# A change to a kernel

A Trainium2 kernel in raw Bass. Each change is traced through the code before it is run; then its result is given, and at the end why.

## The inputs

The reference program's inputs, by name, type and shape:

~~~text
x: float32 [8, 128, 128]
cond_512: float32 [8, 64]
L0_cond_W_dec: float32 [64, 3870]
L0_cond_b_dec: float32 [3870]
L0_cond_V: float32 [30, 128]
L0_ffn_q_w: float32 [128, 128]
L0_ffn_q_b: float32 [128]
L0_ffn_k_w: float32 [128, 64]
L0_ffn_k_b: float32 [64]
L0_ffn_v_w: float32 [128, 64]
L0_ffn_v_b: float32 [64]
L0_ffn_o_w: float32 [128, 128]
L0_ffn_o_b: float32 [128]
L0_ffn_router_w: float32 [128, 8]
L0_ffn_router_b: float32 [8]
L0_ffn_w1: float32 [8, 128, 256]
L0_ffn_b1: float32 [8, 256]
L0_ffn_w2: float32 [8, 256, 128]
L0_ffn_b2: float32 [8, 128]
L1_cond_k_aff_w: float32 [128, 64]
L1_cond_k_aff_b: float32 [128]
L1_cond_k_w: float32 [128, 128]
L1_cond_k_b: float32 [128]
L1_cond_o_aff_w: float32 [128, 64]
L1_cond_o_aff_b: float32 [128]
L1_cond_o_w: float32 [128, 128]
L1_cond_o_b: float32 [128]
L1_ffn_router_w: float32 [8, 128]
L1_ffn_w1: float32 [8, 128, 512]
L1_ffn_w2: float32 [8, 512, 128]
~~~

## The kernel

This version passes the check below. Parts that the changes do not touch are left out, as marked.

~~~python
from contextlib import ExitStack
import concourse.bass as bass
from concourse import mybir
BATCH, SEQ, D = 8, 128, 128
TOK = BATCH * SEQ
HALF = 512
HALVES = TOK // HALF
PER_HALF = HALF // SEQ
COND = 64
RANK = 30
HEADS, KPH = 16, 4
GROUPS = HEADS // 4
E = 8
CHUNKS = (256 // 128, 512 // 128)
H1, D1 = 16, D // 16
NEAR = H1 // 2 + 1
MOE_SCALE = 0.3
DEMOD_EPS = 1e-8
TOP_EPS = 1e-8
F32 = mybir.dt.float32
FR = mybir.dt.float32r
F16 = mybir.dt.float16
ALU = mybir.AluOpType
ACT = mybir.ActivationFunctionType
AX = mybir.AxisListType
def columns(*fields):
    at, found = 0, {}
    for name, width in fields:
        found[name] = (at, at + width)
        at += width
    return found, at
ROWS = 32
COND_AT, COND_W = columns(("cond", ROWS), ("ubias", 128), ("kaff", D), ("oaff", D), ("wdec", ROWS * D))
QKV = 3 * HEADS * KPH
PROJ_AT, PROJ_W = columns(("vt", 128), ("w", QKV), ("bias", QKV), ("one", 1), ("mq", 1), ("mk", 1), ("vrep", 128), ("ident", 128), ("spread", 128))
CONST_AT, CONST_W = columns(
    ("ident", 128), ("wk", D), ("wk_t", D), ("wo_t", D), ("kb", D), ("ow", D), ("rw0", E), ("rw1", E),
    ("rb", BATCH * E), ("rank", BATCH * E), ("b1", E * CHUNKS[0]), ("ob0", 1), ("ob1", 1))
JOBS = [(layer, e, half) for layer in range(2) for e in range(E) for half in range(HALVES)]
CHUNK_LIST = [(j, fc) for j, (layer, _, _) in enumerate(JOBS) for fc in range(CHUNKS[layer])]
FIRST_CHUNK = {j: c for c, (j, fc) in enumerate(CHUNK_LIST) if fc == 0}
# ... lines 42 to 50 stand in the diff
LAG = 2
def program(nc, cond_pack, proj_pack, x_t, const_pack, sel_pack, w_layer0, w_layer1, out):
    with ExitStack() as ctx:
        def sb(name, shape, dt=F32):
            return ctx.enter_context(nc.sbuf_tensor(name, shape, dt))
        def sem(name):
            return ctx.enter_context(nc.semaphore(name))
        bank = [ctx.enter_context(nc.psum_tensor(f"bank{i}", [128, 512], F32)) for i in range(8)]
        early = sb("early", [128, COND_W])
        condp = early[0:COND + 1, :]
        ao = early[:, 0:TOK]
        projp = sb("projp", [128, PROJ_W])
        g = sb("g", [128, 3, 512])
        cbs = sb("cbs", [128, 2, 512])
        xT = sb("xT", [128, TOK])
        const = sb("const", [128, CONST_W])
        selp = sb("selp", [16, E * 128 + 128])
        raw = sb("raw", [128, 2, 1024])
        def C(name):
            a, b = CONST_AT[name]
            return const[:, a:b]
        def PP(name):
            a, b = PROJ_AT[name]
            return projp[:, a:b]
        def CP(name):
# ... lines 76 to 80 left out
        sel = sb("sel", [16, E * 128], FR)
        probs = sb("probs", [128, 2, 4, 512])
        urows = probs[:, 0, 0:2, :].rearrange("p a b -> p (a b)")
        urep = sb("urep", [128, BATCH, 4, ROWS])
# ... lines 85 to 95 left out
        av = sb("av", [128, 2, SEQ])
        rz = sb("rz", [128, SEQ])
        newton = sb("newton", [128, SEQ])
        xhs = sb("xhs", [128, TOK])
        mo = sb("mo", [128, TOK])
        mo_hi = sb("mo_hi", [128, TOK], FR)
        mo_lo = sb("mo_lo", [128, TOK], FR)
        w_hi = sb("w_hi", [128, 3 * 1024], FR)
        w_lo = sb("w_lo", [128, 3 * 1024], FR)
        g_hi = sb("g_hi", [128, 3, 512], FR)
        g_lo = sb("g_lo", [128, 3, 512], FR)
        weighted = sb("weighted", [128, 2, 512])
        acc = xT
        x1 = sb("x1", [128, TOK])
        rt = sb("rt", [128, 8, BATCH, E])
        rs = sb("rs", [128, 8, BATCH, 1])
        parts = sb("parts", [128, BATCH, 2 * E], FR)
        comb_t = sb("comb_t", [16, HALVES, HALF], FR)
        style = sb("style", [128, 2, BATCH])
        style2 = sb("style2", [128, 2, BATCH])
        wsq = sb("wsq", [128, 2, D])
        demod_step = sb("demod_step", [128, 2 * BATCH])
        demod = sb("demod", [128, 2, BATCH])
        wmod = sb("wmod", [128, BATCH, D])
        kx2 = val[:, 0:4, :].rearrange("p a b -> p (a b)").rearrange("p (b c) -> p b c", b=BATCH)
        gram = val[:, 4:6, :].rearrange("p t (s h) -> p t s h", s=H1)
# ... lines 122 to 128 stand in the diff
            a = t[:, ...] if not isinstance(t, bass.AP) else t
            return bass.AP(tensor=a.tensor, offset=a.offset + first, ap=[list(a.ap[0]), *[list(x) for x in dims]])
        def u_copy(blk, n):
            return (urep[:, :, blk, :].rearrange("p b (c k) -> p b c k", c=4)[:, :, :, 4 * n:4 * n + 4],
                    view(bank[4 + n], 0, [[1, BATCH], [32, 4], [128, 4]]))
        ld_proj, ld_cond, ld_x, ld_const = sem("ld_proj"), sem("ld_cond"), sem("ld_x"), sem("ld_const")
        ld_w = [sem("ld_w_even"), sem("ld_w_odd")]
        stored = sem("stored")
        zeros_made, consts_made, sel_done = sem("zeros_made"), sem("consts_made"), sem("sel_done")
        wstack_mm, wstack_done = sem("wstack_mm"), sem("wstack_done")
        u_mm, u_rows, u_tr, u_done, u_copied = sem("u_mm"), sem("u_rows"), sem("u_tr"), sem("u_done"), sem("u_copied")
        style_mm, ubias_done, style_done = sem("style_mm"), sem("ubias_done"), sem("style_done")
        demod_mm, demod_log, demod_read, demod_done, diag_done = (
            sem("demod_mm"), sem("demod_log"), sem("demod_read"), sem("demod_done"), sem("diag_done"))
        wmod_mm, wmod_done, wsq_done = sem("wmod_mm"), sem("wmod_done"), sem("wsq_done")
        val_zero, val_clear, av_read, sums_mm = sem("val_zero"), sem("val_clear"), sem("av_read"), sem("sums_mm")
        t_mm, t_hi, t_done = sem("t_mm"), sem("t_hi"), sem("t_done")
        proj_mm, k_hi, k_done, v_done, hs_done = sem("proj_mm"), sem("k_hi"), sem("k_done"), sem("v_done"), sem("hs_done")
        q_mm, q_hi, s1_mm, mx_done = sem("q_mm"), sem("q_hi"), sem("s1_mm"), sem("mx_done")
        negm_mm, q_done, s2_mm, exp_done = sem("negm_mm"), sem("q_done"), sem("s2_mm"), sem("exp_done")
# ... lines 149 to 156 stand in the diff
            sem("cb_mm"), sem("cb_read"), sem("weighted_done"), sem("acc_done"), sem("x1_done"))
        kx_dup, far_sum = sem("kx_dup"), sem("far_sum")
        kx_mm, kx_done, sub_done, soft_exp, a_done, prod_near, prod_far = (
            sem("kx_mm"), sem("kx_done"), sem("sub_done"), sem("soft_exp"), sem("a_done"), sem("prod_near"), sem("prod_far"))
        att_mm, att_read = sem("att_mm"), sem("att_read")
        dve_chain, pool_chain = sem("dve_chain"), sem("pool_chain")
        block = ctx.enter_context(nc.Block())
        def weight_slot(k):
            return 512 * (k % 6) if k < E else 1024 * ((k - E + 1) % 3)
        def slot_free(k):
            if k < E:
                return k - 6 if k >= 6 else None
            return {0: 3, 1: 5, 2: 7}.get(k - E, k - 3)
        UNITS = [(kind, half, i) for half in range(HALVES)
                 for kind, n in (("k", GROUPS), ("v", half), ("hs", 1)) for i in range(n)]
        PROJ_BANKS = [3, 4, 5, 6, 7]
        def unit_free(u):
            kind = UNITS[u][0]
            n = sum(1 for x in UNITS[:u + 1] if x[0] == kind)
            return {"k": k_done, "v": v_done, "hs": hs_done}[kind], n
        @block.sync
        def _(sp):
            sp.dma_start(condp, cond_pack[:]).then_inc(ld_cond, 16)
            sp.dma_start(projp[:], proj_pack[:]).then_inc(ld_proj, 16)
            sp.dma_start(xT[:], x_t[:]).then_inc(ld_x, 16)
# ... lines 182 to 190 left out
            for half in range(HALVES):
                sp.wait_ge(acc_done, 2 * JOBS_PER_LAYER - HALVES + half + 1)
                sp.dma_start(out[:, half * HALF:(half + 1) * HALF],
                             x1[:, half * HALF:(half + 1) * HALF]).then_inc(stored, 16)
            sp.wait_ge(stored, 16 * HALVES)
        @block.tensor
        def _(pe):
            def mm(dst, lhs, rhs, start=True, stop=True, **kw):
                return nc.tensor.matmul(dst, lhs, rhs, start=start, stop=stop, **kw)
            def keep_warm(n, free_bank):
                for _ in range(n):
                    mm(free_bank[:], zeros[:, 0:128], zeros[:])
            pe.wait_ge(zeros_made, 1)
            keep_warm(WARM_UP, bank[7])
            pe.wait_ge(ld_cond, 16)
            a = COND_AT["wdec"][0]
            for n in range(2):
                for c in range(4):
                    m = mm(bank[1 + n][32 * c:32 * c + 32, :], CP("cond"),
# ... lines 210 to 212 left out
            mm(bank[0][:, 0:8], CP("ubias"), cond)
            mm(bank[0][:, 8:16], CP("kaff"), cond)
            mm(bank[0][:, 16:24], CP("oaff"), cond).then_inc(style_mm, 1)
            pe.wait_ge(ld_proj, 16)
            mm(bank[3][:, 0:QKV], PP("vt"), PP("w")).then_inc(wstack_mm, 1)
# ... lines 218 to 224 left out
            for b in range(BATCH):
                m = mm(bank[1 + b // PER_HALF][:, SEQ * (b % PER_HALF):SEQ * (b % PER_HALF + 1)],
                       urep[:, b, :, :].rearrange("p a b -> p (a b)"), xT[:, SEQ * b:SEQ * (b + 1)])
                if b % PER_HALF == PER_HALF - 1:
                    m.then_inc(t_mm, 1)
            pe.wait_ge(wstack_done, 1)
            for u, (kind, half, i) in enumerate(UNITS):
# ... lines 232 to 237 left out
                if kind == "k":
                    m = mm(dst[:], wst[:, 1, 128 * i:128 * (i + 1)], ts[:, tokens])
                elif kind == "v":
                    for b in range(BATCH):
                        m = mm(dst[:, 64 * b:64 * (b + 1)], ts[:, SEQ * b:SEQ * (b + 1)], wc[:, 128:192])
                else:
                    m = mm(dst[:], vst[:], ts[:, tokens])
# ... lines 245 to 247 left out
            for w in range(2):
                m = mm(bank[0][:, 32 + 8 * w:40 + 8 * w], wsq[:, w, :], style2[:, w, :])
            m.then_inc(demod_mm, 1)
            def queries(b):
                if b >= 2:
                    pe.wait_ge(q_done, b - 1)
                for G in range(GROUPS):
                    m = mm(bank[1 + b % 2][:, 128 * G:128 * (G + 1)], wst[:, 0, 128 * G:128 * (G + 1)],
                           ts[:, SEQ * b:SEQ * (b + 1)], start=G == 0, stop=False, skip_group_check=True)
                m.then_inc(q_mm, 1)
            def first_scores(b, r):
# ... lines 259 to 261 left out
                for G in range(GROUPS):
                    m = mm(bank[3 + r][:, 128 * G:128 * (G + 1)], hi16[rows, b % 2, 128 * G:128 * (G + 1)],
                           kop[rows, G, SEQ * b:SEQ * (b + 1)], tile_position=(32 * r, 0))
# ... lines 265 to 271 left out
            def minus_max(b):
                pe.wait_ge(mx_done, 4 * (b + 1))
                for G in range(GROUPS):
                    m = mm(bank[1 + b % 2][:, 128 * G:128 * (G + 1)], negm[:, b % 2, G, :], ident16[:],
                           start=False, stop=G == GROUPS - 1, skip_group_check=True)
                m.then_inc(negm_mm, 1)
            def sums(b, G):
                cols = slice(128 * G, 128 * (G + 1))
                for r in range(4):
                    h = 4 * G + r
                    m = mm(bank[7][32 * r:32 * r + 32, 0:SEQ], val[:, b, 32 * h:32 * h + 32],
# ... lines 283 to 286 left out
            def spread_sums(b):
# ... lines 288 to 290 left out
                mm(bank[0][:, 0:SEQ], PP("spread"), av[:, b % 2, :]).then_inc(sums_mm, 1)
            def output_projection(b):
                pe.wait_ge(ao_done, b + 1)
                pe.wait_ge(ld_const, 32)
                mm(bank[7][:, 0:SEQ], C("ow"), ao[:, SEQ * b:SEQ * (b + 1)]).then_inc(mo_mm, 1)
            def logits(layer, t):
                pe.wait_ge(mo_done, layer * BATCH + t + 1)
                m = mm(bank[LOGIT_BANK[layer]][:, E * t:E * (t + 1)], mo[:, SEQ * t:SEQ * (t + 1)], C(f"rw{layer}"))
# ... lines 299 to 301 left out
            for b in range(BATCH):
# ... lines 303 to 305 left out
                for r in range(4):
                    rows = slice(32 * r, 32 * r + 32)
                    for G in range(GROUPS):
                        m = mm(bank[3 + r][:, 128 * G:128 * (G + 1)], kop[rows, G, SEQ * b:SEQ * (b + 1)],
                               qop[rows, b % 2, 128 * G:128 * (G + 1)], tile_position=(32 * r, 0))
                    m.then_inc(s2_mm, 1)
                if b == 1:
                    pe.wait_ge(demod_done, 1)
                if b >= 1:
                    spread_sums(b - 1)
                if b >= 2:
                    output_projection(b - 2)
                if b + 1 < BATCH:
                    pe.wait_ge(q_hi, b + 2)
                    for r in range(4):
                        first_scores(b + 1, r)
                if b == 0:
                    pe.wait_ge(v_done, 1)
                if b >= 2:
                    pe.wait_ge(mo_done, b - 1)
                pe.wait_ge(exp_done, 4 * (b + 1))
                for G in range(GROUPS):
                    sums(b, G)
                    if b + 1 < BATCH and G == MAX_AFTER:
                        minus_max(b + 1)
            for t in range(BATCH - 2):
                logits(0, t)
            spread_sums(BATCH - 1)
            output_projection(BATCH - 2)
            logits(0, BATCH - 2)
# ... lines 336 to 355 stand in the diff
            def first_product(c):
                j, fc = CHUNK_LIST[c]
# ... lines 358 to 366 stand in the diff
                tokens = slice(half * HALF, (half + 1) * HALF)
                at = slots(k, fc, 1)
                dst = bank[1 + c % 3][:]
                mm(dst, w_hi[:, at], mo_hi[:, tokens], stop=False)
                mm(dst, w_hi[:, at], mo_lo[:, tokens], start=False, stop=False)
                mm(dst, w_lo[:, at], mo_hi[:, tokens], start=False).then_inc(h_mm, 1)
            def second_product(c):
                j, fc = CHUNK_LIST[c]
# ... lines 375 to 380 stand in the diff
                at = slots(k, n + fc, 1)
                dst = bank[(4, 7)[j % 2]][:]
                mm(dst, w_hi[:, at], g_hi[:, c % 3, :], start=fc == 0, stop=False)
                mm(dst, w_hi[:, at], g_lo[:, c % 3, :], start=False, stop=False)
# ... lines 385 to 411 stand in the diff
                m.then_inc(kx_mm, 1)
            def output(b):
                pe.wait_ge(att_read, b + 1)
                if b >= 2:
                    pe.wait_ge(mo_done, BATCH + b - 1)
                mm(bank[5 + b % 2][:, 0:SEQ], C("wo_t"), att_t[:, b % 2, :]).then_inc(mo_mm, 1)
            for b in range(BATCH):
                if b >= 2:
                    pe.wait_ge(att_read, b - 1)
                pe.wait_ge(far_sum, b + 1)
                for s in FAR_LEFT + NEAR_SLOTS:
                    if s == NEAR_SLOTS[0]:
                        pe.wait_ge(prod_near, b + 1)
                    m = mm(bank[3 + b % 2][:, 0:128], prod[:, b % 2, 128 * s:128 * (s + 1)], C("ident"),
                           start=s == FAR_LEFT[0], stop=s == NEAR_SLOTS[-1])
                m.then_inc(att_mm, 1)
                if b >= 1:
                    output(b - 1)
                if b >= 2:
                    logits(1, b - 2)
# ... lines 432 to 438 stand in the diff
            def activate(dst, src, func, **kw):
                return nc.scalar.activation(dst, src, func, **kw)
            nc.scalar.preload_act_table_set("natural_log_exp_and_others")
            act.wait_ge(u_mm, 2)
            activate(urows[:, 512:1024], bank[2][:], ACT.Copy).then_inc(u_rows, 1)
            act.wait_ge(u_tr, 8)
            for blk in range(4):
                ins = activate(*u_copy(blk, 1), ACT.Copy)
            ins.then_inc(u_copied, 1)
            act.wait_ge(ubias_done, 1)
            for b in range(BATCH):
                if b % PER_HALF == 0:
                    act.wait_ge(t_mm, b // PER_HALF + 1)
                activate(ts[:, SEQ * b:SEQ * (b + 1)],
                         bank[1 + b // PER_HALF][:, SEQ * (b % PER_HALF):SEQ * (b % PER_HALF + 1)],
                         ACT.Identity, bias=ubias[:, b:b + 1]).then_inc(t_hi, 1)
            nk = 0
            for u, (kind, half, i) in enumerate(UNITS):
                src = bank[PROJ_BANKS[u % len(PROJ_BANKS)]][:]
                if kind == "hs":
                    continue
                act.wait_ge(proj_mm, u + 1)
                if kind == "k":
                    if nk >= 2:
                        act.wait_ge(k_done, nk - 1)
                    activate(hi16[:, nk % 2, :], src, ACT.Copy).then_inc(k_hi, 1)
                    nk += 1
                else:
                    act.wait_ge(val_clear, 1)
                    for G in range(GROUPS):
                        ins = activate(view(val[:], (128 + KPH) * G, [[512, BATCH], [32, 4], [1, KPH]]),
                                       view(src, 4 * KPH * G, [[HEADS * KPH, BATCH], [KPH, 4], [1, KPH]]), ACT.Copy)
                    ins.then_inc(v_done, 1)
            def query_parts(b):
                act.wait_ge(q_mm, b + 1)
                if b < 2:
                    act.wait_ge(k_done, GROUPS * HALVES)
                else:
                    act.wait_ge(q_done, b - 1)
                activate(hi16[:, b % 2, :], bank[1 + b % 2][:], ACT.Copy).then_inc(q_hi, 1)
            def first_output(b):
                act.wait_ge(mo_mm, b + 1)
                activate(mo[:, SEQ * b:SEQ * (b + 1)], bank[7][:, 0:SEQ], ACT.Identity, bias=C("ob0")).then_inc(mo_done, 1)
            def read_values(b):
# ... lines 483 to 485 left out
                activate(av[:, b % 2, :], bank[7][:, 0:SEQ], ACT.Copy).then_inc(av_read, 1)
            def inverse_sums(b):
# ... lines 488 to 490 left out
                activate(rz[:], bank[0][:, 0:SEQ], ACT.Ln).then_inc(log_done, 1)
                act.wait_ge(log_done, b + 1)
                activate(rz[:], rz[:], ACT.Exp, scale=-1.0).then_inc(inv_done, 1)
# ... lines 494 to 496 left out
            activate(flat, bank[0][:, 32:48], ACT.Ln, bias=eps[:]).then_inc(demod_log, 1)
            act.wait_ge(demod_log, 1)
            activate(flat, flat, ACT.Exp, scale=-0.5).then_inc(demod_read, 1)
            for b in range(BATCH):
                if b + 1 < BATCH:
                    query_parts(b + 1)
                if b >= 1:
                    read_values(b - 1)
                for r in range(4):
                    act.wait_ge(s2_mm, 4 * b + r + 1)
                    if b >= 2 and r == 0:
                        act.wait_ge(av_mm, b - 1)
                    activate(probs[:, b % 2, r, :], bank[3 + r][:], ACT.Exp,
                             scale=float(KPH) ** -0.5).then_inc(exp_done, 1)
                if b >= 2:
                    first_output(b - 2)
                if b >= 1:
                    inverse_sums(b - 1)
            read_values(BATCH - 1)
            inverse_sums(BATCH - 1)
            first_output(BATCH - 2)
            def soft(q):
                act.wait_ge(sub_done, q + 1)
                pair = amat[:, q % 2, :, :, :].rearrange("p t s h -> p (t s h)")
                activate(pair, pair, ACT.Exp, scale=float(D1) ** -0.5).then_inc(soft_exp, 1)
            def block_output(b):
                act.wait_ge(mo_mm, BATCH + b + 1)
                activate(mo[:, SEQ * b:SEQ * (b + 1)], bank[5 + b % 2][:, 0:SEQ],
                         ACT.Identity, scale=demod[:, 1, b:b + 1], bias=C("ob1")).then_inc(mo_done, 1)
# ... lines 526 to 534 stand in the diff
                    _, e, half = JOBS[j]
                    act.wait_ge(h_mm, c + 1)
                    if c >= 3:
                        act.wait_ge(lo_done, c - 2)
                    a = CONST_AT["b1"][0] + CHUNKS[0] * e + fc
                    bias = dict(bias=const[:, a:a + 1]) if layer == 0 else {}
                    activate(g[:, c % 3, :], bank[1 + c % 3][:], ACT.Gelu, **bias).then_inc(gelu_done, 1)
# ... lines 542 to 560 stand in the diff
                rows = kx2[:, half * PER_HALF:(half + 1) * PER_HALF, :]
                activate(rows[:, :, 128:256], rows[:, :, 0:128], ACT.Copy).then_inc(kx_dup, 1)
                if half == 0:
                    soft(0)
            for b in range(BATCH):
                if b % 2 == 0 and b + 2 < BATCH:
                    soft(b // 2 + 1)
                act.wait_ge(att_mm, b + 1)
                if b >= 2:
                    act.wait_ge(mo_mm, BATCH + b - 1)
                activate(att_t[:, b % 2, :], bank[3 + b % 2][:, 0:128], ACT.Copy,
                         scale=style[:, 1, b:b + 1]).then_inc(att_read, 1)
                if b >= 1:
# ... lines 574 to 581 stand in the diff
            v = nc.vector
            linked = [0]
            def link(ins):
                ins.then_inc(dve_chain, 1)
                linked[0] += 1
                dve.wait_ge(dve_chain, linked[0])
            v.memset(zeros[:], 0.0).then_inc(zeros_made, 1)
            v.memset(negm[:], 0.0)
            v.memset(eps[:], DEMOD_EPS)
            link(v.memset(wst[:].bitcast(F32), 0.0))
            dve.wait_ge(u_mm, 1)
            v.tensor_copy(urows[:, 0:512], bank[1][:]).then_inc(u_rows, 1)
            dve.wait_ge(ld_proj, 16)
            dve.wait_ge(wstack_mm, 1)
            link(v.tensor_tensor(wfull[:], bank[3][:, 0:QKV], PP("bias"), ALU.add))
            v.tensor_copy(ident16[:], PP("ident")).then_inc(consts_made, 1)
            dve.wait_ge(u_tr, 8)
            for blk in range(4):
                ins = v.tensor_copy(*u_copy(blk, 0))
            ins.then_inc(u_done, 1)
            dve.wait_ge(style_mm, 1)
            v.tensor_copy(ubias[:], bank[0][:, 0:8]).then_inc(ubias_done, 1)
            link(v.tensor_copy(style[:].rearrange("p w b -> p (w b)"), bank[0][:, 8:24]))
            v.tensor_tensor(style2[:], style[:], style[:], ALU.mult).then_inc(style_done, 1)
            v.tensor_copy(wc[:], wfull[:])
            link(v.tensor_copy(vst[:], PP("vrep")))
            for rows in (slice(32, 64), slice(96, 128)):
                v.tensor_tensor(vst[rows, :], PP("vrep")[rows, :], vst[rows, :].bitcast(F32), ALU.subtract)
                ins = v.tensor_tensor(wc[rows, :], wfull[rows, :], wc[rows, :].bitcast(F32), ALU.subtract)
            link(ins)
# ... lines 612 to 615 left out
            for b in range(BATCH):
                dve.wait_ge(t_hi, PER_HALF * (b // PER_HALF + 1))
                cols = slice(SEQ * b, SEQ * (b + 1))
                ins = v.scalar_tensor_tensor(
                    ts[64:128, cols], bank[1 + b // PER_HALF][64:128, SEQ * (b % PER_HALF):SEQ * (b % PER_HALF + 1)],
                    ubias[64:128, b:b + 1], ts[64:128, cols].bitcast(F32), ALU.add, ALU.subtract)
                if b % PER_HALF == PER_HALF - 1:
                    ins.then_inc(t_done, 1)
            nk = 0
            for u, (kind, half, i) in enumerate(UNITS):
                src = bank[PROJ_BANKS[u % len(PROJ_BANKS)]][:]
                tokens = slice(half * HALF, (half + 1) * HALF)
                if kind == "k":
                    nk += 1
                    dve.wait_ge(k_hi, nk)
                    v.scalar_tensor_tensor(kop[:, i, tokens], hi16[:, (nk - 1) % 2, :], PP("mk"), src,
                                           ALU.mult, ALU.add).then_inc(k_done, 1)
                elif kind == "hs":
                    dve.wait_ge(proj_mm, u + 1)
                    v.tensor_tensor(xhs[:, tokens], src, xT[:, tokens], ALU.add).then_inc(hs_done, 1)
            def normalise(b):
                dve.wait_ge(inv_done, b + 1)
                link(v.tensor_tensor(newton[:], bank[0][:, 0:SEQ], rz[:], ALU.mult))
                link(v.scalar_tensor_tensor(newton[:], newton[:], 2.0, rz[:], ALU.subtract, ALU.mult))
                v.scalar_tensor_tensor(ao[:, SEQ * b:SEQ * (b + 1)], av[:, b % 2, :], -1.0, newton[:],
                                       ALU.mult, ALU.mult).then_inc(ao_done, 1)
            def split_output(layer, half):
                tokens = slice(half * HALF, (half + 1) * HALF)
                dve.wait_ge(mo_done, layer * BATCH + PER_HALF * (half + 1))
                link(v.tensor_copy(mo_hi[:, tokens], mo[:, tokens]))
                v.tensor_tensor(mo_lo[:, tokens], mo[:, tokens], mo_hi[:, tokens].bitcast(F32),
                                ALU.subtract).then_inc(mo_split, 1)
            def demodulation():
                flat = demod[:].rearrange("p w b -> p (w b)")
                dve.wait_ge(demod_read, 1)
                link(v.tensor_tensor(demod_step[:], flat, flat, ALU.mult))
                link(v.scalar_tensor_tensor(demod_step[:], bank[0][:, 32:48], DEMOD_EPS, demod_step[:], ALU.add, ALU.mult))
                link(v.tensor_scalar(demod_step[:], demod_step[:], -0.5, 1.5, ALU.mult, ALU.add))
                v.tensor_tensor(flat, flat, demod_step[:], ALU.mult).then_inc(demod_done, 1)
                dve.wait_ge(demod_done, 1)
                for b in range(BATCH):
                    ins = v.tensor_scalar(diag[:, b, :], PP("ident"), demod[:, 0, b:b + 1], None, ALU.mult)
                ins.then_inc(diag_done, 1)
            for b in range(BATCH):
                for r in range(4):
                    dve.wait_ge(s1_mm, 4 * b + r + 1)
                    if b >= 2 and r == 0:
                        dve.wait_ge(negm_mm, b - 1)
                    v.tensor_reduce(negm[:, b % 2, :, 32 * r + 16:32 * r + 17],
                                    bank[3 + r][:].rearrange("p (g t) -> p g t", g=GROUPS),
                                    AX.X, ALU.max, negate=True).then_inc(mx_done, 1)
                dve.wait_ge(negm_mm, b + 1)
                dve.wait_ge(q_hi, b + 1)
                v.scalar_tensor_tensor(qop[:, b % 2, :], hi16[:, b % 2, :], PP("mq"), bank[1 + b % 2][:],
# ... lines 670 to 682 stand in the diff
                top, inv, most, second, total = (rs[:, i, :, :] for i in (0, 1, 2, 3, 4))
                src = bank[LOGIT_BANK[layer]][:, 0:BATCH * E].rearrange("p (t e) -> p t e", t=BATCH)
                rank = C("rank").rearrange("p (t e) -> p t e", t=BATCH)
                def pick(dst, values, largest):
                    link(v.tensor_tensor(key, values, largest.to_broadcast(wide), ALU.is_equal))
                    link(v.tensor_tensor(key, key, rank, ALU.mult))
                    link(v.tensor_reduce(most, key, AX.X, ALU.max))
                    link(v.tensor_tensor(dst, key, most.to_broadcast(wide), ALU.is_equal))
                dve.wait_ge(rt_mm, layer + 1)
                if layer == 0:
                    link(v.tensor_tensor(logits, src, C("rb").rearrange("p (t e) -> p t e", t=BATCH), ALU.add))
                else:
                    link(v.tensor_copy(logits, src))
                link(v.tensor_reduce(top, logits, AX.X, ALU.max))
# ... lines 697 to 720 stand in the diff
                if j >= 2:
# ... lines 722 to 746 stand in the diff
                tokens = slice(half * HALF, (half + 1) * HALF)
                dve.wait_ge(acc_done, JOBS_PER_LAYER - HALVES + half + 1)
                v.scalar_tensor_tensor(x1[:, tokens], acc[:, tokens], MOE_SCALE, xhs[:, tokens],
                                       ALU.mult, ALU.add).then_inc(x1_done, 1)
            def keys(half):
                dve.wait_ge(kx_mm, half + 1)
                v.tensor_tensor(kx2[:, half * PER_HALF:(half + 1) * PER_HALF, 0:128],
                                bank[1 + half][:].rearrange("p (t c) -> p t c", t=PER_HALF),
                                view(C("kb"), 0, [[0, PER_HALF], [1, 128]]), ALU.add).then_inc(kx_done, 1)
            def mark(ins):
                ins.then_inc(dve_chain, 1)
                linked[0] += 1
                return linked[0]
            def head_products(q):
                pair = kx2[:, 2 * q:2 * q + 2, :]
                dve.wait_ge(kx_dup, q // 2 + 1)
                return mark(v.tensor_tensor(dots.rearrange("p (t s c) -> p t s c", t=2, s=NEAR),
                                            view(pair, 0, [[256, 2], [0, NEAR], [1, 128]]),
                                            view(pair, 0, [[256, 2], [D1, NEAR], [1, 128]]), ALU.mult))
            def near_scores(q, done):
                dve.wait_ge(dve_chain, done)
                return mark(v.tensor_reduce(gram[:, :, 0:NEAR, 0:H1],
                                            dots.rearrange("p (t s h d) -> p t s h d", t=2, s=NEAR, h=H1), AX.X, ALU.add))
            def double_heads(q, done):
# ... lines 771 to 776 left out
            def maxima(q, done):
                dve.wait_ge(dve_chain, done)
                return mark(v.tensor_reduce(small[:, q % 2, 0, :, :], gram[:, :, :, 0:H1].rearrange("p t s h -> p t h s"),
                                            AX.X, ALU.max))
            def less_maximum(q, done):
# ... lines 782 to 784 left out
                v.tensor_tensor(amat[:, q % 2, :, :, :], gram[:, :, :, 0:H1],
                                view(small[:, q % 2, 0, :, :], 0, [[H1, 2], [0, H1], [1, H1]]),
                                ALU.subtract).then_inc(sub_done, 1)
            def exponentials_sum(q):
                dve.wait_ge(soft_exp, q + 1)
                return mark(v.tensor_reduce(small[:, q % 2, 1, :, :], amat[:, q % 2, :, :, :].rearrange("p t s h -> p t h s"),
                                            AX.X, ALU.add))
# ... lines 792 to 831 left out
            split_output(1, 0)
# ... lines 833 to 835 left out
        def _(pool):
# ... lines 837 to 840 left out
            def split_weights(k):
# ... lines 842 to 845 left out
                if slot_free(k) is not None:
                    pool.wait_ge(y_mm, END_CHUNK[slot_free(k) * HALVES + HALVES - 1])
# ... lines 848 to 850 left out
                p.tensor_tensor(w_lo[:, at], raw[:, k % 2, 0:width], w_hi[:, at].bitcast(F32),
                                ALU.subtract).then_inc(w_done, 1)
            def accumulate(j):
                layer, _, half = JOBS[j]
                total = acc if layer == 0 else x1
                tokens = slice(half * HALF, (half + 1) * HALF)
                pool.wait_ge(weighted_done, j + 1)
                if j >= 1:
                    pool.wait_ge(acc_done, j)
                p.tensor_tensor(total[:, tokens], total[:, tokens], weighted[:, j % 2, :], ALU.add).then_inc(acc_done, 1)
            def layer_of_experts(layer):
                for e in range(E):
# ... lines 863 to 867 left out
                    for half in range(HALVES):
                        accumulate(k * HALVES + half)
            for k in range(6):
                split_weights(k)
                if k == 0:
                    pool.wait_ge(ld_const, 32)
                    for w, name in enumerate(("wk_t", "wo_t")):
                        p.tensor_tensor(wsq[:, w, :], C(name), C(name), ALU.mult).then_inc(wsq_done, 1)
            pool.wait_ge(acc_init, HALVES)
            layer_of_experts(0)
            split_weights(E + 1)
            for b in range(BATCH):
# ... lines 880 to 888 left out
                first, second = (prod[:, i, 128 * n:128 * (n + 3)] for n in (NEAR, NEAR + 3))
                p.tensor_tensor(first, first, second, ALU.add).then_inc(far_sum, 1)
            pool.wait_ge(kx_mm, HALVES)
            layer_of_experts(1)
def kernel(**inputs):
# ... lines 894 to 942 left out
    sel = np.zeros((2, E, E, 128), f32)
    for e in range(E):
        sel[:, e, e] = 1.0
    sel_pack = np.concatenate([sel.reshape(16, E * 128), np.tile(t["L0_ffn_b2"], (2, 1))], 1)
# ... lines 947 to 964 left out
    return np.ascontiguousarray(r.results[0]["out_t"].T).reshape(BATCH, SEQ, D)
~~~

## The check

Each version is built for the chip and then run in the instruction-level simulator with its race detector on. The run must end, and the outputs must be finite and agree with the reference within bounds. A version can fail by a data race, a semaphore race, a deadlock, NaN or inf, wrong values, a read of memory that it has not written, or a refusal by the build. The simulator fills memory that was never written with NaN and refuses most reads of bytes that still belong to an earlier tile. The race detector takes semaphore waits and drains, with what follows from them, as order. Queue order serves between TensorE's matmuls and transposes, except in the row-tile case below; on another engine it does not order a compute instruction's write after an earlier compute instruction's read, whatever the distance. It also counts as data races, when nothing orders them, two engines on one PSUM bank and 32-partition quadrant, reads included; two matmuls from different row tiles of one tiling mode into one bank and quadrant; and two Pool instructions in which different Q7 cores both read or both write the same 16 partitions, the cores being counted from each operand's start partition. A wait on an engine's compute instruction covers its earlier compute instructions. Most reads of SBUF or PSUM bytes last written under another tensor's name are refused, padding included.

## Change 1, to the kernel above

~~~diff
--- before.py
+++ after.py
@@ -42,9 +42,10 @@
 END_CHUNK = {j: c + 1 for c, (j, fc) in enumerate(CHUNK_LIST)}
 JOBS_PER_LAYER = E * HALVES
 WARM_UP = 14
-B2_AFTER = (4, 6)
-ROUTING_FILL = 12
-LOGIT_BANK = (3, 7)
+B2_AFTER = (8, 11)
+LOGIT_BANK = (6, 7)
+ROUTE_AFTER = (5, 7)
+WMOD_AFTER = (20, 24)
 MAX_AFTER = 1
 NEAR_SLOTS = list(range(NEAR))
 FAR_LEFT = list(range(NEAR, NEAR + 3)) + list(range(NEAR + 6, H1))
@@ -122,7 +123,7 @@
         amat = val[:, 6:8, :].rearrange("p i (t s h) -> p i t s h", t=2, s=H1)
         dots = early[:, 0:2 * NEAR * D]
         att_t = early[:, 2 * NEAR * D:2 * NEAR * D + 2 * SEQ].rearrange("p (i c) -> p i c", i=2)
-        diag = g[:, 0:2, :].rearrange("p a b -> p (a b)").rearrange("p (b c) -> p b c", b=BATCH)
+        diag = urep[:].rearrange("p b a r -> p b (a r)")
         prod = probs[:, :, :, :].rearrange("p i a b -> p i (a b)")
         small = sb("small", [128, 2, 2, 2, H1])
         def view(t, first, dims):
@@ -149,8 +150,8 @@
         av_mm, log_done, inv_done, ao_done = sem("av_mm"), sem("log_done"), sem("inv_done"), sem("ao_done")
         mo_mm, mo_done, mo_split = sem("mo_mm"), sem("mo_done"), sem("mo_split")
         rt_mm, rt_sub, rt_exp, parts_done = sem("rt_mm"), sem("rt_sub"), sem("rt_exp"), sem("parts_done")
-        parts_tr, comb_done, comb_two, b2_mm, acc_init = (
-            sem("parts_tr"), sem("comb_done"), sem("comb_two"), sem("b2_mm"), sem("acc_init"))
+        parts_tr, comb_done, b2_mm, acc_init = (
+            sem("parts_tr"), sem("comb_done"), sem("b2_mm"), sem("acc_init"))
         w_done, h_mm, gelu_done, hi_done, lo_done, y_mm = (
             sem("w_done"), sem("h_mm"), sem("gelu_done"), sem("hi_done"), sem("lo_done"), sem("y_mm"))
         cb_mm, cb_read, weighted_done, acc_done, x1_done = (
@@ -336,20 +337,26 @@
             output_projection(BATCH - 1)
             logits(0, BATCH - 1)
             def route(layer):
-                if layer == 0:
-                    pe.wait_ge(diag_done, 1)
-                    for b in range(BATCH):
-                        m = mm(bank[5 + b // PER_HALF][:, SEQ * (b % PER_HALF):SEQ * (b % PER_HALF + 1)],
-                               C("wk"), diag[:, b, :])
-                    m.then_inc(wmod_mm, 1)
-                pe.wait_ge(rt_exp, layer + 1)
-                keep_warm(ROUTING_FILL, bank[4])
                 pe.wait_ge(parts_done, layer + 1)
                 for half in range(HALVES):
                     for t in range(PER_HALF):
-                        m = nc.tensor.transpose(bank[(0, 7)[half]][0:16, 128 * t:128 * (t + 1)],
+                        m = nc.tensor.transpose(bank[(0, 6)[half]][0:16, 128 * t:128 * (t + 1)],
                                                 parts[:, half * PER_HALF + t, :].bitcast(F32), C("ident"))
                     m.then_inc(parts_tr, 1)
+            def broadcast(j):
+                _, e, half = JOBS[j]
+                if j >= 2:
+                    pe.wait_ge(cb_read, j - 1)
+                mm(bank[5 + j % 2][:], sel[:, 128 * e:128 * (e + 1)], comb_t[:, half, :]).then_inc(cb_mm, 1)
+            def modulated_keys(half):
+                if half == 0:
+                    pe.wait_ge(diag_done, 1)
+                    pe.wait_ge(acc_init, HALVES)
+                else:
+                    pe.wait_ge(wmod_done, half)
+                for b in range(half * PER_HALF, (half + 1) * PER_HALF):
+                    m = mm(bank[0][:, SEQ * (b % PER_HALF):SEQ * (b % PER_HALF + 1)], C("wk"), diag[:, b, :])
+                m.then_inc(wmod_mm, 1)
             def slots(k, first, count):
                 base = weight_slot(k) + 128 * first
                 return slice(base, base + 128 * count)
@@ -358,9 +365,8 @@
                 layer, e, half = JOBS[j]
                 k = layer * E + e
                 if fc == 0:
-                    if j >= 2:
-                        pe.wait_ge(cb_read, j - 1)
-                    mm(bank[5 + j % 2][:], sel[:, 128 * e:128 * (e + 1)], comb_t[:, half, :]).then_inc(cb_mm, 1)
+                    if e == 0:
+                        pe.wait_ge(mo_split, layer * HALVES + half + 1)
                     pe.wait_ge(w_done, k + 1)
                 if c >= 3:
                     pe.wait_ge(hi_done, c - 2)
@@ -375,6 +381,8 @@
                 layer, e, half = JOBS[j]
                 k = layer * E + e
                 n = CHUNKS[layer]
+                if fc == 0 and e > 0:
+                    broadcast(j)
                 if fc == 0 and j >= 2:
                     pe.wait_ge(weighted_done, j - 1)
                 pe.wait_ge(lo_done, c + 1)
@@ -385,27 +393,29 @@
                 mm(dst, w_lo[:, at], g_hi[:, c % 3, :], start=False, stop=fc == n - 1).then_inc(y_mm, 1)
             def experts(layer):
                 first, end = FIRST_CHUNK[layer * JOBS_PER_LAYER], END_CHUNK[(layer + 1) * JOBS_PER_LAYER - 1]
-                pe.wait_ge(mo_split, HALVES * (layer + 1))
-                pe.wait_ge(comb_done, layer + 1)
-                pe.wait_ge(comb_two, layer + 1)
-                pe.wait_ge(wmod_done, 1)
-                pe.wait_ge(sel_done, 1)
                 for c in range(first, end + LAG):
                     if c < end:
                         first_product(c)
                     if c - LAG >= first:
                         second_product(c - LAG)
+                    if c == first + ROUTE_AFTER[layer]:
+                        route(layer)
+                        pe.wait_ge(sel_done, 1)
+                        pe.wait_ge(comb_done, HALVES * (layer + 1))
+                        broadcast(layer * JOBS_PER_LAYER)
+                        broadcast(layer * JOBS_PER_LAYER + 1)
+                    if layer == 0 and c in WMOD_AFTER:
+                        modulated_keys(WMOD_AFTER.index(c))
                     if layer == 0 and c in B2_AFTER:
                         half = B2_AFTER.index(c)
                         if half == 1:
                             pe.wait_ge(acc_init, 1)
                         mm(bank[0][:], selp[:, E * 128:], comb_t[:, half, :].bitcast(F32)).then_inc(b2_mm, 1)
-            route(0)
             experts(0)
             for half in range(HALVES):
                 pe.wait_ge(x1_done, half + 1)
                 if half == 0:
-                    pe.wait_ge(wmod_done, 1)
+                    pe.wait_ge(wmod_done, HALVES)
                 for b in range(half * PER_HALF, (half + 1) * PER_HALF):
                     m = mm(bank[1 + half][:, SEQ * (b % PER_HALF):SEQ * (b % PER_HALF + 1)],
                            x1[:, SEQ * b:SEQ * (b + 1)], wmod[:, b, :])
@@ -432,7 +442,6 @@
             output(BATCH - 1)
             logits(1, BATCH - 2)
             logits(1, BATCH - 1)
-            route(1)
             experts(1)
         @block.scalar
         def _(act):
@@ -526,9 +535,6 @@
             def routing(layer):
                 act.wait_ge(rt_sub, layer + 1)
                 activate(rt[:, 1, :, :], rt[:, 0, :, :], ACT.Exp).then_inc(rt_exp, 1)
-            def second_weights(layer):
-                act.wait_ge(parts_tr, HALVES * (layer + 1))
-                activate(comb_t[:, 1, :], bank[7][0:16, :], ACT.Copy).then_inc(comb_two, 1)
             def experts(layer):
                 for c in range(FIRST_CHUNK[layer * JOBS_PER_LAYER], END_CHUNK[(layer + 1) * JOBS_PER_LAYER - 1]):
                     j, fc = CHUNK_LIST[c]
@@ -542,19 +548,19 @@
                     if c >= 3:
                         act.wait_ge(y_mm, c - 2)
                     activate(g_hi[:, c % 3, :], bank[1 + c % 3][:], ACT.Gelu, **bias).then_inc(hi_done, 1)
+                    if layer == 0 and c in WMOD_AFTER:
+                        half = WMOD_AFTER.index(c)
+                        act.wait_ge(wmod_mm, half + 1)
+                        for b in range(half * PER_HALF, (half + 1) * PER_HALF):
+                            ins = activate(wmod[:, b, :], bank[0][:, SEQ * (b % PER_HALF):SEQ * (b % PER_HALF + 1)],
+                                           ACT.Copy, scale=style[:, 0, b:b + 1])
+                        ins.then_inc(wmod_done, 1)
                     if layer == 0 and c in B2_AFTER:
                         half = B2_AFTER.index(c)
                         act.wait_ge(b2_mm, half + 1)
                         activate(acc[:, half * HALF:(half + 1) * HALF], bank[0][:], ACT.Copy).then_inc(acc_init, 1)
             first_output(BATCH - 1)
             routing(0)
-            act.wait_ge(wmod_mm, 1)
-            for b in range(BATCH):
-                ins = activate(wmod[:, b, :], bank[5 + b // PER_HALF][:, SEQ * (b % PER_HALF):SEQ * (b % PER_HALF + 1)],
-                               ACT.Copy, scale=style[:, 0, b:b + 1])
-            ins.then_inc(wmod_done, 1)
-            nc.scalar.preload_act_table_set("gelu_and_others")
-            second_weights(0)
             experts(0)
             for half in range(HALVES):
                 act.wait_ge(kx_done, half + 1)
@@ -574,8 +580,6 @@
                     block_output(b - 1)
             block_output(BATCH - 1)
             routing(1)
-            nc.scalar.preload_act_table_set("gelu_and_others")
-            second_weights(1)
             experts(1)
         @block.vector
         def _(dve):
@@ -670,13 +674,14 @@
                                        ALU.mult, ALU.add).then_inc(q_done, 1)
                 if b == 0:
                     demodulation()
+                if b == BATCH - 2:
+                    split_output(0, 0)
                 if b >= 2:
                     normalise(b - 2)
             dve.wait_ge(ld_const, 32)
             v.tensor_copy(sel[:], selp[:, 0:E * 128]).then_inc(sel_done, 1)
             normalise(BATCH - 2)
             normalise(BATCH - 1)
-            split_output(0, 0)
             def routing(layer):
                 wide = [128, BATCH, E]
                 logits, p, one, key, two, rest = (rt[:, i, :, :] for i in (2, 1, 3, 4, 5, 6))
@@ -697,24 +702,35 @@
                 v.tensor_tensor(rt[:, 0, :, :], logits, top.to_broadcast(wide), ALU.subtract).then_inc(rt_sub, 1)
                 split_output(layer, 1)
                 dve.wait_ge(rt_exp, layer + 1)
-                link(v.tensor_reduce(total, p, AX.X, ALU.add))
+                first = FIRST_CHUNK[layer * JOBS_PER_LAYER]
+                v.tensor_reduce(total, p, AX.X, ALU.add)
                 link(v.tensor_reduce(top, p, AX.X, ALU.max))
                 pick(one, p, top)
+                lower_part(first)
                 link(v.scalar_tensor_tensor(rest, one, -2.0, p, ALU.mult, ALU.add))
                 link(v.tensor_reduce(second, rest, AX.X, ALU.max))
+                lower_part(first + 1)
                 pick(two, rest, second)
+                lower_part(first + 2)
                 link(v.tensor_tensor(one, one, two, ALU.add))
                 v.tensor_tensor(one, one, p, ALU.mult)
                 link(v.tensor_tensor(inv, top, second, ALU.add))
                 if layer == 0:
                     link(v.scalar_tensor_tensor(inv, total, TOP_EPS, inv, ALU.mult, ALU.add))
                 link(v.reciprocal(inv, inv))
+                lower_part(first + 3)
                 link(v.tensor_tensor(one, one, inv.to_broadcast(wide), ALU.mult))
                 link(v.tensor_copy(parts[:, :, 0:E], one))
                 v.tensor_tensor(parts[:, :, E:2 * E], one, parts[:, :, 0:E].bitcast(F32),
                                 ALU.subtract).then_inc(parts_done, 1)
-                dve.wait_ge(parts_tr, layer * HALVES + 1)
-                v.tensor_copy(comb_t[:, 0, :], bank[0][0:16, :]).then_inc(comb_done, 1)
+                for c in range(first + 4, first + ROUTE_AFTER[layer]):
+                    lower_part(c)
+                for half in range(HALVES):
+                    dve.wait_ge(parts_tr, layer * HALVES + half + 1)
+                    v.tensor_copy(comb_t[:, half, :], bank[(0, 6)[half]][0:16, :]).then_inc(comb_done, 1)
+                broadcast_read(layer * JOBS_PER_LAYER)
+                broadcast_read(layer * JOBS_PER_LAYER + 1)
+                weigh(layer * JOBS_PER_LAYER)
             def weigh(j):
                 dve.wait_ge(y_mm, END_CHUNK[j])
                 dve.wait_ge(cb_read, j + 1)
@@ -722,25 +738,29 @@
                     dve.wait_ge(acc_done, j - 1)
                 v.tensor_tensor(weighted[:, j % 2, :], bank[(4, 7)[j % 2]][:], cbs[:, j % 2, :],
                                 ALU.mult).then_inc(weighted_done, 1)
+            def lower_part(c):
+                dve.wait_ge(gelu_done, c + 1)
+                dve.wait_ge(hi_done, c + 1)
+                if c >= 3:
+                    dve.wait_ge(y_mm, c - 2)
+                v.tensor_tensor(g_lo[:, c % 3, :], g[:, c % 3, :], g_hi[:, c % 3, :].bitcast(F32),
+                                ALU.subtract).then_inc(lo_done, 1)
+            def broadcast_read(j):
+                dve.wait_ge(cb_mm, j + 1)
+                if j >= 2:
+                    dve.wait_ge(weighted_done, j - 1)
+                v.tensor_copy(cbs[:, j % 2, :], bank[5 + j % 2][:]).then_inc(cb_read, 1)
             def experts(layer):
-                first, end = FIRST_CHUNK[layer * JOBS_PER_LAYER], END_CHUNK[(layer + 1) * JOBS_PER_LAYER - 1]
-                for c in range(first, end + LAG):
+                first_job = layer * JOBS_PER_LAYER
+                first, end = FIRST_CHUNK[first_job], END_CHUNK[first_job + JOBS_PER_LAYER - 1]
+                for c in range(first + ROUTE_AFTER[layer], end + LAG):
                     if c < end:
-                        dve.wait_ge(gelu_done, c + 1)
-                        dve.wait_ge(hi_done, c + 1)
-                        if c >= 3:
-                            dve.wait_ge(y_mm, c - 2)
-                        v.tensor_tensor(g_lo[:, c % 3, :], g[:, c % 3, :], g_hi[:, c % 3, :].bitcast(F32),
-                                        ALU.subtract).then_inc(lo_done, 1)
-                        j, fc = CHUNK_LIST[c]
-                        if fc == 0:
-                            dve.wait_ge(cb_mm, j + 1)
-                            if j >= 2:
-                                dve.wait_ge(weighted_done, j - 1)
-                            v.tensor_copy(cbs[:, j % 2, :], bank[5 + j % 2][:]).then_inc(cb_read, 1)
-                    d = c - LAG
-                    if first <= d and END_CHUNK[CHUNK_LIST[d][0]] == d + 1:
-                        weigh(CHUNK_LIST[d][0])
+                        lower_part(c)
+                    j, fc = CHUNK_LIST[c - LAG]
+                    if fc == 0 and j >= first_job + HALVES:
+                        broadcast_read(j)
+                    if END_CHUNK[j] == c - LAG + 1 and j > first_job:
+                        weigh(j)
             routing(0)
             experts(0)
             for half in range(HALVES):
~~~

### Trace

1. Hunks in order.
   - Constants: `B2_AFTER` (4, 6) becomes (8, 11). `LOGIT_BANK` becomes (6, 7). `ROUTE_AFTER` (5, 7) and `WMOD_AFTER` (20, 24) are new. `ROUTING_FILL` goes.
   - `diag` moves from `g[:, 0:2]` to `urep`.
   - Semaphore `comb_two` is removed.
   - PE `route`: the wk products, the fill and the `rt_exp` wait go. The second transpose half moves from bank 7 to bank 6. `broadcast` (banks 5 and 6) and `modulated_keys` (bank 0) are new.
   - PE `first_product` loses its `cb_mm` matmul and gains a `mo_split` wait. `second_product` calls `broadcast(j)` for e > 0.
   - PE `experts` drops five entry waits and holds `route`, the first broadcasts and the wmod products at given chunks. The x1 stage waits `wmod_done` >= 2.
   - ACT: `second_weights` and the gelu preloads go. The wmod copies move to chunks 20 and 24.
   - DVE: `split_output(0, 0)` moves into the b loop. `routing` interleaves `lower_part`, copies both comb halves, and ends with two broadcast reads and `weigh`. `experts` starts at `first + ROUTE_AFTER[layer]`.

2. `diag` on `urep`: are the old bytes still being read? `urep` is [128, 8, 4, 32], so the view is [128, 8, 128] under the same tensor name. Its reader is the t product, which increments `t_mm`; ACT waits `t_mm`, then increments `t_hi`, and DVE waits `t_hi` before reaching `demodulation()`. The write of `diag` is ordered after those reads, and PE waits `diag_done` before the new read.

3. `LOGIT_BANK[0] = 6`: bank 6 is `bank[3 + r]` for r = 3, last read by ACT's Exp of b = 7. PE waits `exp_done` >= 32 before that iteration's sums, ahead of `logits(0, 0)`. The half-1 transposes overwrite bank 6 only after `parts_done`, which follows DVE's linked read of the logits. `broadcast(1)` overwrites it after `comb_done` >= 2. No conflict there.

4. Layer 1 logits sit in bank 7, which also takes y of odd jobs. Job 17 first writes it in `second_product(first + 4)`, which waits `lo_done` for chunk first + 4. That `lower_part` follows the read of `src` in DVE's program, and the read was linked. Ordered.

5. `split_output(0, 0)` at b = 6 needs `mo_done` >= 4. `first_output(3)` runs in ACT's b = 5 iteration, from PE's `output_projection(3)` at b = 5, which needs `ao_done` 4 from DVE's `normalise(3)` at b = 5. All of these precede DVE's b = 6 place, so no cycle.

6. Layer 0 start, run by hand. `CHUNKS[0]` is 2, so chunk c belongs to job c // 2, and LAG is 2.
   - PE at c = 2 runs `second_product(0)`, which needs `lo_done` 1. DVE gives it after `pick(one, p, top)`, with `lower_part(first)`.
   - PE at c = 5 runs `first_product(5)` and `second_product(3)` (`lo_done` 4, given by `lower_part(first + 3)`), then `route`, waiting `parts_done`.
   - DVE sets `parts_done` after only four lower parts, so no wait there looks ahead of PE. `lower_part(4)` needs `y_mm` >= 2, met by `second_product(1)` at c = 3.
   - PE then waits `comb_done` 2 and issues broadcasts 0 and 1. DVE reads them and runs `weigh(0)` (`y_mm` >= 2, met).
   The interleaving through c = 5 runs.

7. The later `B2_AFTER`: who needs its results, and when? ACT increments `acc_init` once at c = 8 and once at c = 11. Pool has `pool.wait_ge(acc_init, HALVES)`, value 2, before `layer_of_experts(0)`, so `accumulate(0)` and the first `acc_done` cannot come before PE's second b2 matmul at c = 11. Suspicion: does PE need an `acc_done` before c = 11?

8. DVE after routing, from c = 5.
   - c = 5: `lower_part(5)`; chunk 3 ends job 1, so `weigh(1)`. `weighted_done` = 2.
   - c = 6: `lower_part(6)`; chunk 4 opens job 2, so `broadcast_read(2)`, with `cb_mm` 3 and `weighted_done` 1 both met.
   - c = 7: `lower_part(7)`, `lo_done` = 8; chunk 5 ends job 2, so `weigh(2)`. It has `if j >= 2:` and `dve.wait_ge(acc_done, j - 1)`, so it waits `acc_done` >= 1, which guards reuse of `weighted[:, 0, :]`.
   DVE stops there until Pool runs `accumulate(0)`.

9. PE meanwhile.
   - c = 6: `second_product(4)`, job 2, waits `weighted_done` 1: met.
   - c = 8: `second_product(6)`, job 3, issues `broadcast(3)` with `cb_read` 2 met, and waits `weighted_done` 2: met. `lo_done` 7: met. Then b2 half 0 is issued.
   - c = 9: `second_product(7)` needs `lo_done` 8: met.
   - c = 10: `first_product(10)` waits `hi_done` 8, which ACT reaches. `second_product(8)` is job 4, fc = 0. `broadcast(4)` needs `cb_read` 3, met by DVE's c = 6. Then `pe.wait_ge(weighted_done, j - 1)` asks for 3, and only `weigh(2)` supplies the third increment.
   PE stops here, one trip before c = 11.

10. ACT at c = 8: `h_mm` 9, `lo_done` 6 and `y_mm` 6 are met, `b2_mm` is 1, so `acc_init` = 1. At c = 11 it needs `h_mm` 12, which PE never issues. Pool stays on `acc_init` >= 2.

11. The cycle, with each link quoted:
   - PE, c = 10: `pe.wait_ge(weighted_done, j - 1)` with j = 4 waits for DVE's `weigh(2)`.
   - DVE: `dve.wait_ge(acc_done, j - 1)` with j = 2 waits for Pool's `accumulate(0)`.
   - Pool: `pool.wait_ge(acc_init, HALVES)` waits for ACT's second initialisation.
   - ACT: `act.wait_ge(b2_mm, half + 1)` at c = 11 waits for PE's matmul at c = 11, behind the blocked `second_product(8)` in PE's stream.
   Could another increment release it? `acc_init` is raised only in that ACT branch, `acc_done` only in `accumulate`, and `weighted_done` only in `weigh`. None is reachable. The unseen lines of `layer_of_experts` come after Pool's wait and cannot move `accumulate` ahead of it.

12. Would the former values have escaped? With (4, 6), the second b2 matmul was issued at c = 6 after `second_product(4)`, needing only `weighted_done` 1, which needs no `acc_done`. The deadline is therefore before PE's c = 10, and 11 misses it.

13. Remaining places, briefly. Bank 0 goes from transposes to b2 after `comb_done` 2, and from b2 to wk products after `acc_init` 2; `wmod_done` 1 guards the second half. `total` loses its link, but later links wait on later DVE instructions before it is read. The Trainium skill's ScalarE page says the back end places a table load before each activation that needs one, so the dropped gelu preloads leave the values alone.

14. Weighing. The printed banks and buffers up to chunk 10 show no unordered access. The four-engine cycle over `weighted_done`, `acc_done`, `acc_init` and `b2_mm` arises from program order and counts alone, so it occurs on every schedule. The forecast is a deadlock in layer 0, with PE held at c = 10.

Verdict before the run: it deadlocks (chance of passing: 3 in 100).

### Result

The version deadlocked.

~~~text
DeadlockException: Deadlock detected!
simulate(): machine quiescent with 6 timeline(s) still parked — deadlock:
  Core 0: PL waits for ACT, ACT waits for PE, PE waits for DVE, DVE waits for PL.
  Core 0: PL is stuck at I-3714 (EventSemaphore, just before kernel.py:880): acc_init (Sem162) is 1 and must be >= 2. ACT I-2151 (Activation, kernel.py:449) would add 1, but comes 3 instructions after I-2146, where ACT is stuck.
  Core 0: ACT is stuck at I-2146 (EventSemaphore, just before kernel.py:449): h_mm (Sem164) is 11 and must be >= 12. PE I-875 (Matmult, kernel.py:200) would add 1, but comes 6 instructions after I-868, where PE is stuck; 84 more instructions would add to it.
  Core 0: PE is stuck at I-868 (EventSemaphore, just before kernel.py:200): weighted_done (Sem171) is 2 and must be >= 3. DVE I-2967 (TensorTensor, kernel.py:739) would add 1, but DVE is stuck at it; 29 more instructions would add to it.
  Core 0: DVE is stuck at I-2967 (TensorTensor, kernel.py:739): acc_done (Sem172) is 0 and must be >= 1. PL I-3715 (TensorTensor, kernel.py:880) would add 1, but comes 1 instruction after I-3714, where PL is stuck; 31 more instructions would add to it.
  Core 0: SP is stuck at I-72 (DMACopy, kernel.py:191): w_done (Sem163) is 6 and must be >= 7. PL I-3723 (TensorTensor, kernel.py:871) would add 1, but comes 6 instructions after I-3714, where PL is stuck; 9 more instructions would add to it.
~~~

## Trying a fix

Step 11 found this cycle, and steps 7 to 10 lead to it. The message agrees: PE lacks `weighted_done` 3, DVE `acc_done` 1, PL `acc_init` 2 and ACT `h_mm` 12. The trigger is the 11 in `B2_AFTER`; the second b2 matmul must be issued by c = 9.

~~~diff
--- before.py
+++ after.py
@@ -43,5 +43,5 @@
 JOBS_PER_LAYER = E * HALVES
 WARM_UP = 14
-B2_AFTER = (8, 11)
+B2_AFTER = (8, 9)
 LOGIT_BANK = (6, 7)
 ROUTE_AFTER = (5, 7)
~~~

PE reaches c = 9 with `weighted_done` at 2 and `lo_done` at 8. ACT then initialises the second half, Pool runs `accumulate(0)`, and `weigh(2)` frees `second_product(8)`. The `acc_init` 1 wait still guards bank 0, and its increment comes from ACT's c = 8. The wk products keep their own waits. A race or wrong value past chunk 10, which the deadlock hid, or a conflict in the left-out lines remains the main risk; the printed waits show none. Chance of passing: 86 in 100.

The patched version passed the check.

The pass confirms that issuing the second matmul at c = 9 breaks the ring, and that no check hit was hidden behind it on this schedule; the patched version was not run on a chip. The patch cures the fault and gives up only the later place of half 1. By the code, `accumulate(j)` could instead wait `acc_init` >= j + 1 for j < `HALVES`, replacing Pool's wait for both halves. That was not run.

## Why change 1 failed

The deciding rule comes from the code and the message: a queue held at a wait cannot issue its later instructions. The blamed waits also stand in the first kernel. There `B2_AFTER = (4, 6)` protected them, because both initialisations came before PE first needed an `acc_done`.

A chip would hang too: the Trainium skill's hang page names an unsatisfiable set of semaphore waits as a usual cause. A chip run was not run.

The trace in hindsight. The forecast was right. Steps 7 to 11 decided it: step 7 asked the question, steps 8 and 9 placed DVE and PE, and step 11 closed the ring. The message confirms the ring. It shows ACT at `h_mm` 12, as step 10 says; step 11 quotes ACT's `b2_mm` wait, which ACT had not yet reached. Both increments come from PE's c = 11, so the ring is the same.

Step 12 is false in "needing only `weighted_done` 1": `second_product(4)` also waits `lo_done` 5, and the second matmul waits `acc_init` 1. Its conclusion stands, and the patched version, with the matmul at c = 9, meets the deadline it names. It leaves out that in the changed order a matmul at c = 4 would read `comb_t` before `route` at c = 5 (not run).

The patched version's pass settles, for the checker, the doubts closed in steps 2 to 6 and 13. No second fault was named.

To carry over. When a one-time initialisation is moved later in a software-pipelined loop over several in-order queues, find the first trip whose buffer-reuse wait depends on it through the other engines. The producer must be issued before that trip blocks, and after whatever fills its own inputs.
